# A change to a kernel

A Trainium2 kernel in raw Bass for eight cores. Each change is traced through the code before it is run; then its result is given, and at the end why.

## The inputs

From the reference program:

~~~python
kernel_name = 'mk_sandwich_d1_jaxref_1024_69ee8c'
def setup_inputs(seed: int = 0):
    np.random.seed(seed)
    _w = jnp.asarray
    def _L0_attn_setup():
        import jax, jax.numpy as jnp
        import numpy as np
        B, S, D = (1, 4096, 1024)
        H, W = (16, 512)
        HD = D // H
        key = jax.random.key(seed)
        k1, k2, k3 = jax.random.split(key, 3)
        x = jax.random.normal(k1, (B, S, D), dtype=jnp.float32)
        w_qkv = jax.random.normal(k2, (D, 3 * D), dtype=jnp.float32) * 0.02
        w_out = jax.random.normal(k3, (D, D), dtype=jnp.float32) * 0.02
        return {'x': x, 'w_qkv': w_qkv, 'w_out': w_out}
    _L0_attn_in = _L0_attn_setup()
    def _L0_ffn_setup():
        import jax, jax.numpy as jnp
        import numpy as np
        B, S, D = (1, 2048, 1024)
        I = 2048
        E = 8
        K = 2
        LIMIT = 7.0
        ALPHA = 1.702
        EPS = 1e-05
        def _swiglu(h):
            x_glu = jnp.minimum(h[..., ::2], LIMIT)
            x_lin = jnp.clip(h[..., 1::2], -LIMIT, LIMIT)
            return x_glu * jax.nn.sigmoid(ALPHA * x_glu) * (x_lin + 1.0)
        def _moe(t, gate_w, gate_b, mlp1_w, mlp1_b, mlp2_w, mlp2_b):
            T = t.shape[0]
            logits = t @ gate_w + gate_b
            top_v, top_i = jax.lax.top_k(logits, K)
            probs = jax.nn.softmax(top_v, axis=-1)
            w = jnp.zeros((T, E), t.dtype).at[jnp.arange(T)[:, None], top_i].set(probs)
            def body(acc, ew):
                w1, b1, w2, b2, we = ew
                h = _swiglu(t @ w1 + b1)
                y = h @ w2 + b2
                return (acc + we[:, None] * y, None)
            acc0 = jnp.zeros((T, t.shape[1]), t.dtype)
            acc, _ = jax.lax.scan(body, acc0, (mlp1_w, mlp1_b, mlp2_w, mlp2_b, w.T))
            return acc
        key = jax.random.key(seed)
        ks = jax.random.split(key, 4)
        s = 0.02
        return {'x': jax.random.normal(ks[0], (B, S, D), jnp.float32), 'norm_scale': jnp.ones((D,), jnp.float32), 'gate_w': jax.random.normal(ks[1], (D, E), jnp.float32) * s, 'gate_b': jnp.zeros((E,), jnp.float32), 'mlp1_w': jax.random.normal(ks[2], (E, D, 2 * I), jnp.float32) * s, 'mlp1_b': jnp.zeros((E, 2 * I), jnp.float32), 'mlp2_w': jax.random.normal(ks[3], (E, I, D), jnp.float32) * s, 'mlp2_b': jnp.zeros((E, D), jnp.float32)}
    _L0_ffn_in = _L0_ffn_setup()
    _d = {
        "L0_attn_x": _L0_attn_in["x"],
        "L0_attn_w_qkv": _L0_attn_in["w_qkv"],
        "L0_attn_w_out": _L0_attn_in["w_out"],
        "L0_ffn_norm_scale": _L0_ffn_in["norm_scale"],
        "L0_ffn_gate_w": _L0_ffn_in["gate_w"],
        "L0_ffn_gate_b": _L0_ffn_in["gate_b"],
        "L0_ffn_mlp1_w": _L0_ffn_in["mlp1_w"],
        "L0_ffn_mlp1_b": _L0_ffn_in["mlp1_b"],
        "L0_ffn_mlp2_w": _L0_ffn_in["mlp2_w"],
        "L0_ffn_mlp2_b": _L0_ffn_in["mlp2_b"],
    }
    _x0 = _d["L0_attn_x"]
    _d["L0_attn_x"] = jax.random.normal(jax.random.fold_in(jax.random.key(seed), 1), (8, 2048, 1024), dtype=_x0.dtype)
    del _x0
    return _d
~~~

## The kernel

This version passes the check below. Parts that the changes do not touch are left out, as marked.

~~~python
import numpy as np
import concourse.bass as bass
import concourse.mybir as mybir
from concourse.bass_utils import run_bass_kernel_spmd
from concourse.bass import ds
from concourse.alu_op_type import AluOpType as OP
from contextlib import ExitStack
F32 = mybir.dt.float32
BF16 = mybir.dt.bfloat16
I32 = mybir.dt.int32
AF = mybir.ActivationFunctionType
AX = mybir.AxisListType
S, D, H, HD, W = 2048, 1024, 16, 64, 512
C = S // W
NT = S // 128
KC = D // 128
E, IH = 8, 2048
HC = IH // 128
U, NP = 4, 2
UW, DW = KC * 1024, 4 * D
B = 128
NB = 39
assert NB == E + (2 * S - 1) // B
NU = NB * U
NTH = S // B
SKIP = 1 << 20
# ... lines 27 to 37 left out
def schedule():
# ... lines 39 to 63 left out
    for g in range(C * KC + 2):
# ... lines 65 to 103 left out
        for i, kind in enumerate(kinds):
            group(g + t0 + i * w, g + t0 + (i + 1) * w, *kind)
            add(g + t0 + (i + 1) * w, {"qp": "qevict", "kp": "kevict", "v": "vevict", "o": "oevict"}[kind[0]], *kind[1:])
# ... lines 107 to 122 left out
def build_nc():
    nc = bass.Bass("TRN2", target_bir_lowering=False, detect_race_conditions=False)
    x_d = nc.dram_tensor("x", [S, D], F32, kind="ExternalInput")
    wqkv_d = nc.dram_tensor("wqkv", [D, 3 * D], F32, kind="ExternalInput")
    wout_d = nc.dram_tensor("wout", [D, D], F32, kind="ExternalInput")
# ... lines 128 to 139 stand in the diff
    x1_d = nc.dram_tensor("x1", [S, D], F32)
    es = ExitStack()
    def sb(n, sh, dt):
        return es.enter_context(nc.sbuf_tensor(n, sh, dt))
    def sem(n):
        return es.enter_context(nc.semaphore(n))
    gwt = sb("gwt", [128, KC * E], F32)
    gbt = sb("gbt", [128, E], F32)
    idf = sb("idf", [128, 128], F32)
    idb = sb("idb", [128, 128], BF16)
    ust = sb("ust", [128, 128], BF16)
    onesb = sb("onesb", [128, 128], BF16)
    cdesc = sb("cdesc", [128, E], F32)
# ... lines 153 to 159 stand in the diff
    icol = sb("icol", [128, 1], F32)
    mark = sb("mark", [128, 8], F32)
    par_in, xl_in, xr_in = sem("par_in"), [sem(f"xl{i}_in") for i in range(4)], [sem("xr0_in"), sem("xr1_in")]
    wv_in, wqk_in, wo_in = [sem("wv0_in"), sem("wv1_in")], [sem("wqk0_in"), sem("wqk1_in")], sem("wo_in")
    iota_ok, const_ok = sem("iota_ok"), sem("const_ok")
    x1_st, wbf_st = [sem("x10_st"), sem("x11_st")], [sem(f"wbf{i}_st") for i in range(E)]
    lnvar, lninv, t1_ok, t1T_mm, t1f_ok = sem("lnvar"), sem("lninv"), sem("t1_ok"), sem("t1T_mm"), sem("t1f_ok")
    v_mm, v_ok, qp_mm, qp_ok, kp_mm, kp_ok = sem("v_mm"), sem("v_ok"), sem("qp_mm"), sem("qp_ok"), sem("kp_mm"), sem("kp_ok")
    sc_mm, mx_ok, hl_ok, hlT_mm, hlc_ok = sem("sc_mm"), sem("mx_ok"), sem("hl_ok"), sem("hlT_mm"), sem("hlc_ok")
    shr_in = [sem("shr0_in"), sem("shr1_in")]
    k_mm, p_ok, av_mm, rc_ok, ao_ok = sem("k_mm"), sem("p_ok"), sem("av_mm"), sem("rc_ok"), sem("ao_ok")
    o_mm, oe_ok, ovar, oinv, x1_ok = sem("o_mm"), sem("oe_ok"), sem("ovar"), sem("oinv"), sem("x1_ok")
    esA = ExitStack()
    def sA(n, sh, dt):
        return esA.enter_context(nc.sbuf_tensor(n, sh, dt))
    def pA(n):
        return esA.enter_context(nc.psum_tensor(n, [128, 512], F32))
# ... lines 177 to 189 left out
    xre = sA("xre", [128, 2 * D], F32)
# ... lines 191 to 209 left out
    def sp_attn(e):
        e.dma_start(out=gwt[:, :], in_=gw_d[:, :]).then_inc(par_in, 16)
        e.dma_start(out=gbt[:, :], in_=gb_d[:, :]).then_inc(par_in, 16)
        for what, *a in ORDER:
# ... lines 214 to 219 left out
            elif what == "shiftcopy":
# ... lines 221 to 227 left out
            elif what == "xr":
                c, j = a
                tt = 4 * c + j
                if tt >= 2:
                    e.wait_ge(x1_st[j % 2], 16 * (tt // 2))
                e.dma_start(out=xre[:, (j % 2) * D:(j % 2 + 1) * D],
                            in_=x_d[tt * 128:(tt + 1) * 128, :]).then_inc(xr_in[j % 2], 16)
            elif what == "x1s":
# ... lines 236 to 238 left out
                e.dma_start(out=x1_d[tt * 128:(tt + 1) * 128, :],
                            in_=xre[:, (j % 2) * D:(j % 2 + 1) * D]).then_inc(x1_st[j % 2], 16)
    def pool_attn(e):
        e.iota(icol[:, :], [[0, 1]], channel_multiplier=1,
               allow_small_or_imprecise_dtypes=True).then_inc(iota_ok, 1)
        e.iota(irow[:, :], [[1, 128]], channel_multiplier=0,
               allow_small_or_imprecise_dtypes=True).then_inc(iota_ok, 1)
        e.iota(cdesc[:, :], [[-1, E]], base=E, channel_multiplier=0,
               allow_small_or_imprecise_dtypes=True).then_inc(iota_ok, 1)
        e.iota(cthr[:, :], [[B, NTH]], channel_multiplier=0,
               allow_small_or_imprecise_dtypes=True).then_inc(iota_ok, 1)
        e.iota(cle[:, :], [[1, E], [-1, E]], channel_multiplier=0,
# ... lines 251 to 257 stand in the diff
        for b in range(40):
            op = e.memset(cpow[:, b:b + 1], float(1 << (b % 20)) if b < NB else 0.0)
        op.then_inc(iota_ok, 1)
# ... lines 261 to 267 left out
                e.dma_start(out=wdst[:, :, m + h * 512:m + (h + 1) * 512],
                            in_=wsrc[:, :, m + h * 512:m + (h + 1) * 512]).then_inc(wqk_in[h], 16)
# ... lines 270 to 277 stand in the diff
    def dve_attn(e):
        e.wait_ge(iota_ok, 9)
        e.tensor_scalar(mqb[:, :], irow[:, :], icol[:, :], NEG, OP.is_gt, OP.mult)
        e.tensor_scalar(mkb[:, :], irow[:, :], icol[:, :], NEG, OP.is_lt, OP.mult)
        e.tensor_scalar(idf[:, :], irow[:, :], icol[:, :], None, OP.is_equal)
# ... lines 283 to 294 left out
        for what, *a in ORDER:
# ... lines 296 to 307 left out
            elif what == "lnapply":
# ... lines 309 to 316 left out
            elif what == "t1evict":
# ... lines 318 to 321 left out
            elif what == "kevict":
# ... lines 323 to 330 left out
            elif what == "q":
# ... lines 332 to 334 left out
                e.tensor_reduce(mxv[:, 8 * (g % 2) + n:8 * (g % 2) + n + 1], psS[:, klo:512 + 128 * (n % 4 + 1)],
                                AX.X, OP.max).then_inc(mx_ok, 1)
# ... lines 337 to 379 left out
    def act_attn(e):
        for what, *a in ORDER:
# ... lines 382 to 404 left out
            elif what == "vevict":
                c, half, j = a
                e.wait_ge(v_mm, 8 * c + 4 * half + j + 1)
                if c >= 2:
                    e.wait_ge(av_mm, KCUM[KC * (c - 1) + 4 * half + 4])
                dst = vbuf[c % 2][:, (j * KC + 4 * half) * 192:(j * KC + 4 * half + 4) * 192].rearrange("p (u w) -> p u w", w=192)
                src = psP[1][:, :].rearrange("p (u h w) -> p u h w", h=2, w=64)
                e.copy(dst[:, :, 0:64], src[:, :, 0, :])
                e.copy(dst[:, :, 128:192], src[:, :, 1, :]).then_inc(v_ok, 1)
# ... lines 414 to 439 left out
    def pe_attn(e):
        e.wait_ge(const_ok, 1)
        last = {}
        for what, *a in ORDER:
# ... lines 444 to 454 left out
            elif what in ("qp", "kp"):
                g, kc = a
# ... lines 457 to 468 left out
            elif what == "v":
                c, half, j, kc = a
                if kc == 0:
# ... lines 472 to 474 left out
                    e.wait_ge(wv_in[half], 16)
# ... lines 476 to 517 left out
            elif what == "shiftT":
# ... lines 519 to 522 left out
            elif what == "k":
# ... lines 524 to 539 left out
            elif what == "av":
# ... lines 541 to 561 left out
    esA.close()
    esB = ExitStack()
# ... lines 564 to 578 stand in the diff
    o += 2 * 2048
    xfm = [at(f"xfm{i}", [128, KC * B], BF16, o + i * 2048) for i in range(2)]
    o += 2 * 2048
# ... lines 582 to 604 stand in the diff
        o += -(-(4 if dt != BF16 else 2) * w // 32) * 32
        return t
    o, scr, scr_end = scr, o, o
# ... lines 608 to 621 stand in the diff
    assert o <= scr_end, (o, scr_end)
# ... lines 623 to 629 stand in the diff
    psU = [esB.enter_context(nc.psum_tensor(f"psU{i}", [128, 1024], F32)) for i in range(2)]
    psV = [esB.enter_context(nc.psum_tensor(f"psV{i}", [128, 512], F32)) for i in range(2)]
    psY = esB.enter_context(nc.psum_tensor("psY", [128, 1024], F32))
    ns_in, xst_ok, xri_ok, xv2_ok, xsi_ok = sem("ns_in"), sem("xst_ok"), sem("xri_ok"), sem("xv2_ok"), sem("xsi_ok")
    xs_ok, q_ok, t2_ok, xn_ok, qT_mm, qTa_ok, qTb_ok, g_mm = (sem("xs_ok"), sem("q_ok"), sem("t2_ok"), sem("xn_ok"), sem("qT_mm"),
                                                             sem("qTa_ok"), sem("qTb_ok"), sem("g_mm"))
    gd_ok, ge_ok, mb_ok, rank_mm, oh_ok, lst_mm, idx_ok = (sem("gd_ok"), sem("ge_ok"), sem("mb_ok"), sem("rank_mm"), sem("oh_ok"),
                                                          sem("lst_mm"), sem("idx_ok"))
# ... lines 638 to 644 stand in the diff
                                                          sem("dn_mm"), sem("ye_ok"), sem("yw_ok"))
    zt_st = sem("zt_st")
    x1_in, z_in = [sem(f"x1{i}_in") for i in range(C)], [sem(f"z{i}_in") for i in range(NT)]
    zv_ok, zi_ok, zm_ok, zn_ok, out_ok, out_st = sem("zv_ok"), sem("zi_ok"), sem("zm_ok"), sem("zn_ok"), sem("out_ok"), sem("out_st")
    def b8(t, n=NT):
        return t.unsqueeze(2).broadcast_to([128, n, E])
# ... lines 651 to 656 left out
    def sp_moe(e):
        for i in range(2):
            e.wait_ge(x1_st[i], 8 * NT)
        for cc in range(C):
            e.dma_start(out=xres[:, cc * 4 * D:(cc + 1) * 4 * D].rearrange("p (t d) -> p t d", d=D),
                        in_=x1_d[cc * W:(cc + 1) * W, :].rearrange("(t p) d -> p t d", p=128)).then_inc(x1r_in[cc], 16)
        e.dma_start(out=nsb[:, :], in_=ns_d[0:1, :].broadcast_to([128, D])).then_inc(ns_in, 16)
        for tt in range(NT):
            e.wait_ge(t2_ok, tt + 1)
            e.dma_start(out=t2_d[tt * 128:(tt + 1) * 128, :], in_=t2r[tt % 2][:, :]).then_inc(t2_st[tt % 2], 16)
            e.wait_ge(xn_ok, tt + 1)
# ... lines 668 to 676 stand in the diff
            e.dma_start(out=zin[tt][:, :], in_=zt_d[tt * 128:(tt + 1) * 128, :]).then_inc(z_in[tt], 16)
        for tt in range(NT):
            e.wait_ge(out_ok, tt + 1)
# ... lines 680 to 686 stand in the diff
        def tokens(b):
            e.indirect_dma_start(out=xtm[b % 2][:, :], out_offset=None, in_=t2_d[:, :],
                                 in_offset=bass.IndirectOffsetOnAxis(ap=gidx[:, b:b + 1], axis=0)).then_inc(xtm_in[b % 2], 16)
        def add_rows(b):
            e.wait_ge(yw_ok, b + 1)
            if b >= 1:
# ... lines 693 to 747 stand in the diff
            e.wait_ge(zn_ok, tt + 1)
            e.tensor_tensor(x1b[tt][:, :], x1b[tt][:, :], zin[tt][:, :], OP.add).then_inc(out_ok, 1)
    def pe_moe(e):
        for tt in range(NT):
# ... lines 752 to 755 left out
            for kc in range(KC):
                tr = e.transpose(psU[tt % 2][:, kc * 128:(kc + 1) * 128], qb[tt % 2][:, kc * 128:(kc + 1) * 128], idf[:, :])
# ... lines 758 to 765 left out
        for tt in range(NT):
# ... lines 767 to 769 left out
        for i in range(2 * NT):
            mm = e.matmul(psY[:, 512:512 + 6 * NB], ohr[:, i * 128:(i + 1) * 128], rhs[:, i * 6 * NB:(i + 1) * 6 * NB],
# ... lines 772 to 791 stand in the diff
                pe_hT(e, n - 1)
            if n % U == 1 and n // U + 1 < NB:
                pe_xT(e, n // U + 1)
    def pe_gate(e, tt):
        e.wait_ge(qTa_ok, tt + 1)
        e.wait_ge(qTb_ok, tt + 1)
        for kc in range(KC):
            mm = e.matmul(psV[0][:, tt * E:(tt + 1) * E], qT[tt % 2][:, kc * 128:(kc + 1) * 128],
                          gwt[:, kc * E:(kc + 1) * E], start=(kc == 0), stop=(kc == KC - 1))
        mm.then_inc(g_mm, 1)
    def pe_xT(e, b):
# ... lines 803 to 807 left out
            e.wait_ge(idx_ok, 1)
        for kc in range(KC):
# ... lines 810 to 830 stand in the diff
        e.wait_ge(h_ok, m + 1)
        if k >= 2:
# ... lines 833 to 836 left out
    def pe_down(e, m):
        b, u = divmod(m, U)
        e.wait_ge(tev_ok, turn_h(m) + 1)
        e.wait_ge(dn_in[u // 2], 16 * (b + 1))
        if u == 0 and b >= 1:
            e.wait_ge(ye_ok, b)
        for c in range(4):
            for t in range(2):
                mm = e.matmul(psY[:, t * 512:(t + 1) * 512], hf[m % 2][:, c * B:(c + 1) * B],
                              wdn[u // 2][:, u % 2 * DW + c * D + t * 512:u % 2 * DW + c * D + (t + 1) * 512],
                              start=(u == 0 and c == 0), stop=(u == U - 1 and c == 3))
        mm.then_inc(dn_mm, 1)
    def act_moe(e):
# ... lines 850 to 858 left out
        for tt in range(NT):
            e.wait_ge(q_ok, tt + 1)
            if tt >= 2:
                e.wait_ge(t2_st[tt % 2], 16 * (tt // 2))
            e.activation(t2r[tt % 2][:, :], qb[tt % 2][:, :], AF.Copy, scale=sm["ss"][:, tt:tt + 1]).then_inc(t2_ok, 1)
# ... lines 864 to 866 left out
            e.copy(qT[tt % 2][:, 512:1024], psU[tt % 2][:, 512:1024]).then_inc(qTb_ok, 1)
            if tt >= 2:
                e.wait_ge(xn_st[tt % 2], 16 * (tt // 2))
            e.activation(xnr[tt % 2][:, :], xres[:, tt * D:(tt + 1) * D], AF.Identity, scale=xrr[:, tt:tt + 1],
                         bias=xmr[:, tt:tt + 1]).then_inc(xn_ok, 1)
        e.wait_ge(gd_ok, 1)
        e.activation(sm["dd"][:, :], sm["dd"][:, :], AF.Exp).then_inc(ge_ok, 1)
        act_xfm(e, 0)
        for n in range(NU + 1):
            b, u = divmod(n, U)
            if n < NU:
                e.wait_ge(g_ok, n + 1)
                e.activation(gt[n % 2][:, :], gt[n % 2][:, :], AF.Silu, scale=ALPHA).then_inc(su_ok, 1)
# ... lines 880 to 890 left out
        for tt in range(NT):
# ... lines 892 to 898 left out
    def act_norm(e, tt):
        e.wait_ge(zm_ok, tt + 1)
        e.activation(zin[tt][:, :], zin[tt][:, :], AF.Identity, scale=frr[:, tt:tt + 1],
                     bias=fmr[:, tt:tt + 1]).then_inc(zn_ok, 1)
# ... lines 903 to 908 left out
    def dve_moe(e):
        s = {n: t[:, :] for n, t in sm.items()}
        for tt in range(NT):
# ... lines 912 to 916 left out
        for tt in range(NT):
# ... lines 918 to 931 left out
        for tt in range(NT + 1):
# ... lines 933 to 938 left out
            if tt >= 1:
# ... lines 940 to 942 left out
                e.tensor_copy(qT[(tt - 1) % 2][:, 0:512], psU[(tt - 1) % 2][:, 0:512]).then_inc(qTa_ok, 1)
# ... lines 944 to 962 left out
        e.tensor_reduce(s["mx2"], lg, AX.X, OP.max)
        e.drain()
        e.tensor_tensor(s["dd"], s["mx2"], s["mx"], OP.subtract).then_inc(gd_ok, 1)
        e.tensor_tensor(ky2, lg, b8(s["mx2"]), OP.is_ge)
# ... lines 967 to 969 left out
        e.tensor_reduce(s["kx2"], ky2, AX.X, OP.max)
        e.drain()
        e.tensor_tensor(oh2, ky2, b8(s["kx2"]), OP.is_equal)
# ... lines 973 to 976 left out
        e.tensor_scalar(s["dd"], s["dd"], 1.0, None, OP.add)
# ... lines 978 to 982 left out
        e.tensor_copy(whi[:, :], s["wgt"])
        e.drain()
        e.tensor_tensor(s["wrem"], s["wgt"], whi[:, :], OP.subtract)
        e.drain()
        e.tensor_copy(wmi[:, :], s["wrem"])
        e.drain()
        e.tensor_tensor(s["wrem"], s["wrem"], wmi[:, :], OP.subtract)
        e.drain()
        e.tensor_copy(wlo[:, :], s["wrem"])
        e.wait_ge(rank_mm, 1)
        e.tensor_copy(s["ne"], psY[:, 0:E])
        e.drain()
        e.tensor_tensor(nk8[:, :].rearrange("p (e j) -> p e j", j=NTH), s["ne"].unsqueeze(2).broadcast_to([128, E, NTH]),
                        cthr[:, :].unsqueeze(1).broadcast_to([128, E, NTH]), OP.is_gt)
        e.drain()
        e.tensor_reduce(s["nbk"], nk8[:, :].rearrange("p (e j) -> p e j", j=NTH), AX.X, OP.add)
        e.drain()
        e.tensor_tensor(v8(sm["nkm"]), v8(cle), s["nbk"].unsqueeze(1).broadcast_to([128, E, E]), OP.mult)
        e.drain()
        e.tensor_reduce(s["incl"], v8(sm["nkm"]), AX.X, OP.add)
# ... lines 1003 to 1006 left out
        e.scalar_tensor_tensor(v8(sm["pp"]), s["bas"].unsqueeze(1).broadcast_to([128, NT, E]), float(B),
                               v8(psV[1][:, 0:NT * E]), OP.mult, OP.add)
        e.drain()
        e.tensor_tensor(s["oh1"], s["oh1"], s["pp"], OP.mult)
        e.tensor_tensor(s["oh2"], s["oh2"], s["pp"], OP.mult)
        e.drain()
        e.tensor_reduce(s["pf"][:, 0:NT], oh1, AX.X, OP.add)
        e.tensor_reduce(s["pf"][:, NT:2 * NT], oh2, AX.X, OP.add)
        e.drain()
        e.tensor_copy(posi[:, :], s["pf"])
# ... lines 1017 to 1019 left out
        e.tensor_scalar(rowi[:, :], posi[:, :], 127, None, OP.bitwise_and)
        e.drain()
        e.tensor_copy(s["bf"], blki[:, :])
        e.tensor_copy(s["rf"], rowi[:, :])
        e.drain()
        NI = 2 * NT
        e.tensor_tensor(ohr[:, :].rearrange("p (i r) -> p i r", r=128), s["rf"].unsqueeze(2).broadcast_to([128, NI, 128]),
                        irow[:, :].unsqueeze(1).broadcast_to([128, NI, 128]), OP.is_equal)
        part = rhs[:, :].rearrange("p (i k b) -> p i k b", k=6, b=NB)
        at_b = part[:, :, 2, :]
        e.tensor_tensor(at_b, s["bf"].unsqueeze(2).broadcast_to([128, NI, NB]),
                        cblk[:, :].unsqueeze(1).broadcast_to([128, NI, NB]), OP.is_equal)
        e.drain()
        e.tensor_scalar(part[:, :, 0, :], at_b, icol[:, :], None, OP.mult)
        e.tensor_tensor(part[:, :, 1, :], at_b, ctt[:, :].unsqueeze(2).broadcast_to([128, NI, NB]), OP.mult)
        for k, w in ((3, whi), (4, wmi), (5, wlo)):
            e.tensor_tensor(part[:, :, k, :], at_b, w[:, :].unsqueeze(2).broadcast_to([128, NI, NB]), OP.mult)
# ... lines 1037 to 1039 left out
        e.tensor_tensor(v8(sm["bc8"]), b8(s["bm"], NB), s["incl"].unsqueeze(1).broadcast_to([128, NB, E]), OP.is_ge)
        e.drain()
        e.tensor_reduce(s["ebf"], v8(sm["bc8"]), AX.X, OP.add)
        e.memset(s["skp"][:, 0:1], 0.0)
        e.drain()
        e.tensor_tensor(s["skp"][:, 1:NB], s["ebf"][:, 1:NB], s["ebf"][:, 0:NB - 1], OP.is_equal)
        e.drain()
        e.tensor_scalar(s["skp"], s["skp"], float(SKIP), None, OP.mult)
# ... lines 1048 to 1059 stand in the diff
        e.tensor_copy(dni[:, :], dnf[:, :])
        e.wait_ge(lst_mm, 1)
        e.tensor_copy(s["lst"], psY[:, 512:512 + 6 * NB])
# ... lines 1063 to 1069 left out
        e.tensor_scalar(l6[:, 4, :], s["emp"], float(S), None, OP.mult)
# ... lines 1071 to 1075 left out
        e.drain()
        e.tensor_copy(sidx[:, :], s["tokf"])
        e.drain().then_inc(idx_ok, 1)
# ... lines 1079 to 1132 stand in the diff
            if n >= 2:
                e.wait_ge(hT_mm, n - 1)
            e.drain()
# ... lines 1136 to 1141 stand in the diff
            e.wait_ge(z_in[tt], 16)
            e.bn_stats(fst[:, 12 * tt:12 * tt + 6], z[:, 0:512])
            e.bn_stats(fst[:, 12 * tt + 6:12 * tt + 12], z[:, 512:1024])
# ... lines 1145 to 1150 left out
        dve_mean(e, NT - 1)
    def dve_mean(e, tt):
# ... lines 1153 to 1158 stand in the diff
        if b >= 1:
            e.wait_ge(zt_st, 16 * b)
        for t in range(2):
            op = e.scalar_tensor_tensor(ysb[:, t * 512:(t + 1) * 512], psY[:, t * 512:(t + 1) * 512],
                                        1.0 / ALPHA, b2bc[:, t * 512:(t + 1) * 512], OP.mult, OP.add)
# ... lines 1164 to 1174 left out
def _host_layout(L0_attn_x, L0_attn_w_qkv, L0_attn_w_out, L0_ffn_norm_scale,
                 L0_ffn_gate_w, L0_ffn_gate_b, L0_ffn_mlp1_w, L0_ffn_mlp1_b,
                 L0_ffn_mlp2_w, L0_ffn_mlp2_b):
    f = np.ascontiguousarray
    x = np.asarray(L0_attn_x, dtype=np.float32)
    w1 = np.asarray(L0_ffn_mlp1_w, np.float32)
    w2 = np.asarray(L0_ffn_mlp2_w, np.float32)
    b1 = np.asarray(L0_ffn_mlp1_b, np.float32)
    def cols(a):
# ... lines 1184 to 1190 stand in the diff
        "wout": f(np.asarray(L0_attn_w_out, np.float32)),
        "ns": f(np.asarray(L0_ffn_norm_scale, np.float32).reshape(1, D)),
# ... lines 1193 to 1201 stand in the diff
def kernel(**inputs):
    x, shared = _host_layout(**inputs)
    if "nc" not in _CACHE:
        _CACHE["nc"] = build_nc()
    nc = _CACHE["nc"]
    in_maps = [dict(shared, x=np.ascontiguousarray(x[b])) for b in range(8)]
    res = run_bass_kernel_spmd(nc, in_maps, core_ids=list(range(8)))
    return np.stack([np.asarray(res.results[b]["y"], np.float32) for b in range(8)], axis=0)
~~~

## The check

Each version is built for the chip and then run in the instruction-level simulator with its race detector on. The run must end, and the outputs must be finite and agree with the reference within bounds. A version can fail by a data race, a semaphore race, a deadlock, NaN or inf, wrong values, a read of memory that it has not written, or a refusal by the build. The simulator fills memory that was never written with NaN and refuses most reads of bytes that still belong to an earlier tile.

## Change 1, to the kernel above

~~~diff
--- before.py
+++ after.py
@@ -128,12 +128,13 @@
     ns_d = nc.dram_tensor("ns", [1, D], F32, kind="ExternalInput")
     gw_d = nc.dram_tensor("gatew", [128, KC * E], F32, kind="ExternalInput")
     gb_d = nc.dram_tensor("gateb", [128, E], F32, kind="ExternalInput")
-    wup_d = nc.dram_tensor("wup", [E * U * 128, UW], F32, kind="ExternalInput")
+    wua_d = nc.dram_tensor("wua", [E * NP * 128, UW], F32, kind="ExternalInput")
+    wuc_d = nc.dram_tensor("wuc", [E * NP * 128, UW], F32, kind="ExternalInput")
     wdn_d = nc.dram_tensor("wdn", [E * NP * 128, 2 * DW], F32, kind="ExternalInput")
-    b1_d = nc.dram_tensor("b1", [E * 2, 2 * 1024], F32, kind="ExternalInput")
+    b1_d = nc.dram_tensor("b1", [E, U * 1024], F32, kind="ExternalInput")
     b2_d = nc.dram_tensor("b2", [E, D], F32, kind="ExternalInput")
     y_d = nc.dram_tensor("y", [S, D], F32, kind="ExternalOutput")
-    wub_d = nc.dram_tensor("wub", [E * U * 128, UW], BF16)
+    wub_d = nc.dram_tensor("wub", [E * NP * 128, UW], BF16)
     wdb_d = nc.dram_tensor("wdb", [E * NP * 128, 2 * DW], BF16)
     t2_d = nc.dram_tensor("t2", [S, D], BF16)
     zt_d = nc.dram_tensor("zt", [S + B, D], F32)
@@ -153,7 +154,7 @@
     cthr = sb("cthr", [128, NTH], F32)
     cle = sb("cle", [128, E * E], F32)
     cblk = sb("cblk", [128, NB], F32)
-    cpj = sb("cpj", [128, U], F32)
+    cpj = sb("cpj", [128, NP], F32)
     cpow = sb("cpow", [128, 40], F32)
     ctt = sb("ctt", [128, 2 * NT], F32)
     irow = sb("irow", [128, 128], F32)
@@ -251,7 +252,7 @@
                allow_small_or_imprecise_dtypes=True).then_inc(iota_ok, 1)
         e.iota(cblk[:, :], [[1, NB]], channel_multiplier=0,
                allow_small_or_imprecise_dtypes=True).then_inc(iota_ok, 1)
-        e.iota(cpj[:, :], [[128, U]], channel_multiplier=1,
+        e.iota(cpj[:, :], [[128, NP]], channel_multiplier=1,
                allow_small_or_imprecise_dtypes=True).then_inc(iota_ok, 1)
         e.iota(ctt[:, :], [[0, 2], [1, NT]], channel_multiplier=0,
                allow_small_or_imprecise_dtypes=True).then_inc(iota_ok, 1)
@@ -270,8 +271,8 @@
         e.dma_start(out=woutb[:, :].rearrange("p (k m) -> p k m", k=KC),
                     in_=wout_d[:, :].rearrange("(k p) m -> p k m", p=128)).then_inc(wo_in, 16)
         for i in range(E):
-            r0, r1 = i * NP * 128, i * U * 128
-            e.dma_start(out=wub_d[r1:r1 + U * 128, :], in_=wup_d[r1:r1 + U * 128, :],
+            r0 = i * NP * 128
+            e.dma_start(out=wub_d[r0:r0 + NP * 128, :], in_=wua_d[r0:r0 + NP * 128, :],
                         max_dma_last_dim=8192).then_inc(wbf_st[i], 16)
             e.dma_start(out=wdb_d[r0:r0 + NP * 128, :], in_=wdn_d[r0:r0 + NP * 128, :],
                         max_dma_last_dim=8192).then_inc(wbf_st[i], 16)
@@ -564,15 +565,16 @@
     def at(n, sh, dt, off):
         return nc.alloc_sbuf_tensor_at(n, sh, dt, offset=off)
     base = nc.lookup_mloc(mark.name).addr + 32
-    wupd = at("wupd", [128, 2 * U * UW], BF16, base)
-    o = base + 4 * U * UW
+    wupa = [at(f"wupa{u}", [128, UW], BF16, base + u * 2 * UW) for u in range(NP)]
+    o = base + NP * 2 * UW
     wdn = [at(f"wdn{j}", [128, 2 * DW], BF16, o + j * 4 * DW) for j in range(NP)]
     dn0 = o
     o += NP * 4 * DW
-    b1bc = at("b1bc", [128, U * 1024], F32, o)
-    xnr = [at(f"xnr{i}", [128, D], F32, o + i * 4096) for i in range(2)]
-    t2r = [at(f"t2r{i}", [128, D], BF16, o + 8192 + i * 2048) for i in range(2)]
-    o += U * 4096
+    wupc = at("wupc", [128, 2 * NP * UW], BF16, o)
+    spare = o + NP * 2 * UW
+    o += 2 * NP * 2 * UW
+    b1bc = [at(f"b1bc{i}", [128, U * 1024], F32, o + i * 4096 * U) for i in range(2)]
+    o += 2 * 4096 * U
     b2bc = at("b2bc", [128, D], F32, o)
     o += 4096
     xtm = [at(f"xtm{i}", [128, D], BF16, o + i * 2048) for i in range(2)]
@@ -582,23 +584,28 @@
     scr = o
     gt = [at(f"gt{i}", [128, 512], F32, o + i * 2048) for i in range(2)]
     o += 2 * 2048
-    lt = at("lt", [128, 512], F32, o)
-    o += 2048
+    lt = [at(f"lt{i}", [128, 512], F32, o + i * 2048) for i in range(2)]
+    o += 4096
     ht = [at(f"ht{i}", [128, 512], BF16, o + i * 1024) for i in range(2)]
     o += 2 * 1024
     hf = [at(f"hf{i}", [128, 4 * B], BF16, o + i * 1024) for i in range(2)]
     o += 2 * 1024
     ysb = at("ysb", [128, D], F32, o)
     o += 4096
-    half = base + 2 * U * UW
-    xres = at("xres", [128, NT * D], F32, half)
+    xres = at("xres", [128, NT * D], F32, spare)
     qb = [at(f"qb{i}", [128, D], F32, dn0 + i * 4096) for i in range(2)]
     qT = [at(f"qT{i}", [128, D], F32, dn0 + 8192 + i * 4096) for i in range(2)]
     nsb = at("nsb", [128, D], F32, dn0 + 16384)
-    ohr = at("ohr", [128, 2 * NT * 128], BF16, half)
-    rhs = at("rhs", [128, 2 * NT * 6 * NB], BF16, half + 8192)
-    x1b = [at(f"x1b{i}", [128, D], F32, base + i * 4096) for i in range(NT)]
-    zin = [at(f"zin{i}", [128, D], F32, half + i * 4096) for i in range(NT)]
+    t2r = [at(f"t2r{i}", [128, D], BF16, dn0 + 20480 + i * 2048) for i in range(2)]
+    xnr = [at(f"xnr{i}", [128, D], F32, dn0 + 24576 + i * 4096) for i in range(2)]
+    ohr = at("ohr", [128, 2 * NT * 128], BF16, spare)
+    rhs = at("rhs", [128, 2 * NT * 6 * NB], BF16, spare + 8192)
+    x1_at = [spare + i * 4096 for i in range(8)] + [spare + 32768 + 16384 + i * 4096 for i in range(4)] + \
+        [base + i * 4096 for i in range(4)]
+    z_at = [base + 16384 + i * 4096 for i in range(4)] + [dn0 + 32768 + i * 4096 for i in range(8)] + \
+        [dn0 + i * 4096 for i in range(4)]
+    x1b = [at(f"x1b{i}", [128, D], F32, x1_at[i]) for i in range(NT)]
+    zin = [at(f"zin{i}", [128, D], F32, z_at[i]) for i in range(NT)]
     def keep(n, w, dt):
         nonlocal o
         t = at(n, [128, w], dt, o)
@@ -608,14 +615,13 @@
     sm = {}
     for n, w in (("st6", NT * 12), ("mv", NT * 2), ("va", NT), ("rr", NT), ("vr", NT), ("ss", NT),
                  ("lg", NT * E), ("oh1", NT * E), ("oh2", NT * E), ("ky", NT * E), ("ky2", NT * E), ("mx", NT), ("kx", NT),
-                 ("mx2", NT), ("kx2", NT), ("dd", NT), ("pp", NT * E), ("pf", 2 * NT), ("bf", 2 * NT), ("rf", 2 * NT), ("ne", E),
+                 ("mx2", NT), ("kx2", NT), ("dd", NT), ("pp", NT * E), ("sk2", NB), ("chg", 40), ("cvs", NB * NP), ("pf", 2 * NT), ("bf", 2 * NT), ("rf", 2 * NT), ("ne", E),
                  ("nkm", E * E), ("nbk", E), ("incl", E), ("bas", E), ("tot", 1), ("bm", NB), ("bc8", NB * E), ("pq", NB * E),
-                 ("ebf", NB), ("skp", NB), ("wr", NB), ("nb", NB), ("kk", NB), ("par", 40), ("msk", 40), ("m2", 2), ("b2f", NB), ("wrem", 2 * NT), ("wgt", 2 * NT),
+                 ("ebf", NB), ("skp", NB), ("wr", NB), ("nb", NB), ("kk", NB), ("msk", 40), ("m2", 2), ("b2f", NB), ("wrem", 2 * NT), ("wgt", 2 * NT),
                  ("lst", 6 * NB), ("tokf", NB), ("emp", NB)):
         sm[n] = keep(n, w, F32)
     nk8 = keep("nk8", E * NTH, F32)
-    dnf, b1f = keep("dnf", NB * NP, F32), keep("b1f", NB * 2, F32)
-    ebi = keep("ebi", NB, I32)
+    dnf, b1f = keep("dnf", NB * NP, F32), keep("b1f", NB, F32)
     whi, wmi, wlo = keep("whi", 2 * NT, BF16), keep("wmi", 2 * NT, BF16), keep("wlo", 2 * NT, BF16)
     mb = keep("mb", NT * E, BF16)
     posi, blki, rowi = keep("posi", 2 * NT, I32), keep("blki", 2 * NT, I32), keep("rowi", 2 * NT, I32)
@@ -623,7 +629,7 @@
     o = scr
     fst, fmv, frr, fmr = keep("fst", NT * 12, F32), keep("fmv", NT * 2, F32), keep("frr", NT, F32), keep("fmr", NT, F32)
     o = scr_end
-    dni, upi, mski, b1i, b2i = keep("dni", NB * NP, I32), keep("upi", NB * 2 * U, I32), keep("mski", 2, I32), keep("b1i", NB * 2, I32), keep("b2i", NB, I32)
+    dni, sti, mski, b1i, b2i = keep("dni", NB * NP, I32), keep("sti", NB * NP, I32), keep("mski", 2, I32), keep("b1i", NB, I32), keep("b2i", NB, I32)
     gidx, sidx, wsl = keep("gidx", NB, I32), keep("sidx", NB, I32), keep("wsl", NB, F32)
     xmv, xrr, xmr = keep("xmv", 2 * NT, F32), keep("xrr", NT, F32), keep("xmr", NT, F32)
     assert o <= SB_END
@@ -638,7 +644,7 @@
     t2_st, xn_st = [sem("t20_st"), sem("t21_st")], [sem("xn0_st"), sem("xn1_st")]
     x1r_in = [sem(f"x1r{i}_in") for i in range(C)]
     b1_in, b2_in = [sem("b10_in"), sem("b11_in")], sem("b2_in")
-    up_in, dn_in, nxt_ok = [sem(f"up{u}_in") for u in range(U)], [sem(f"dn{j}_in") for j in range(NP)], sem("nxt_ok")
+    up_in, st_in, cp_ok, dn_in, nxt_ok = [sem(f"up{u}_in") for u in range(U)], [sem(f"st{j}_in") for j in range(NP)], sem("cp_ok"), [sem(f"dn{j}_in") for j in range(NP)], sem("nxt_ok")
     xtm_in = [sem(f"xtm{i}_in") for i in range(2)]
     xT_mm, hT_mm, tev_ok = sem("xT_mm"), sem("hT_mm"), sem("tev_ok")
     up_mm, g_ok, l_ok, su_ok, h_ok, dn_mm, ye_ok, yw_ok = (sem("up_mm"), sem("g_ok"), sem("l_ok"), sem("su_ok"), sem("h_ok"),
@@ -668,9 +674,11 @@
             e.dma_start(out=zt_d[tt * 128:(tt + 1) * 128, :], in_=xnr[tt % 2][:, :]).then_inc(xn_st[tt % 2], 16)
         for tt in range(NT):
             if tt == 0:
-                e.wait_ge(up_mm, (NB - 1) * U)
-            if tt % 4 == 0:
-                e.wait_ge(up_in[tt // 4], 16 + 32 * (NB - 1))
+                e.wait_ge(cp_ok, NP * (NB - 1))
+            elif tt == 8:
+                e.wait_ge(l_ok, (NB - 1) * U)
+            elif tt == 12:
+                e.wait_ge(up_mm, (NB - 1) * U + 1)
             e.dma_start(out=x1b[tt][:, :], in_=x1_d[tt * 128:(tt + 1) * 128, :]).then_inc(x1_in[tt // 4], 16)
         e.wait_ge(zt_st, 16 * NB)
         for tt in range(NT):
@@ -680,7 +688,7 @@
             e.dma_start(out=y_d[tt * 128:(tt + 1) * 128, :], in_=x1b[tt][:, :]).then_inc(out_st, 16)
         e.wait_ge(out_st, 16 * NT)
     def pool_moe(e):
-        up_most, dn_most, b1_most, b2_most = e.to_reg(E * U * 128 - 1), e.to_reg(E * NP * 128 - 1), e.to_reg(2 * E - 1), e.to_reg(E - 1)
+        w_most, b_most = e.to_reg(E * NP * 128 - 1), e.to_reg(E - 1)
         def fetch(dst, table, idx, most, done):
             e.indirect_dma_start(out=dst, out_offset=None, in_=table[:, :], in_offset=bass.IndirectOffsetOnAxis(ap=idx, axis=0),
                                  bounds_check=most, oob_is_err=False).then_inc(done, 16)
@@ -693,55 +701,61 @@
                 e.wait_ge(zt_st, 16 * b)
             e.indirect_dma_start(out=zt_d[:, :], out_offset=bass.IndirectOffsetOnAxis(ap=sidx[:, b:b + 1], axis=0),
                                  in_=ysb[:, :], in_offset=None, compute_op=OP.add).then_inc(zt_st, 16)
-        def ahead(b, u):
-            e.wait_ge(up_mm, b * U + u + 1)
-            e.wait_ge(up_in[u], 16 + 32 * b)
-            for p in range(2):
-                v = (2 * b + p) * U + u
-                fetch(wupd[:, (p * U + u) * UW:(p * U + u + 1) * UW], wub_d, upi[:, v:v + 1], up_most, up_in[u])
+        def stage(t, j):
+            fetch(wupc[:, (NP + j) * UW:(NP + j + 1) * UW], wuc_d, sti[:, NP * t + j:NP * t + j + 1], w_most, st_in[j])
+        for i in range(2):
+            e.wait_ge(x1_st[i], 8 * NT)
+        for j in range(NP):
+            e.dma_start(out=wupc[:, j * UW:(j + 1) * UW], in_=wuc_d[j * 128:(j + 1) * 128, :],
+                        max_dma_last_dim=8192).then_inc(up_in[NP + j], 16)
         e.wait_ge(wbf_st[0], 32)
-        for u in range(U):
-            e.dma_start(out=wupd[:, u * UW:(u + 1) * UW], in_=wub_d[u * 128:(u + 1) * 128, :]).then_inc(up_in[u], 16)
+        for u in range(NP):
+            e.dma_start(out=wupa[u][:, :], in_=wub_d[u * 128:(u + 1) * 128, :]).then_inc(up_in[u], 16)
         e.wait_ge(g_mm, NT)
+        for i in range(2):
+            e.wait_ge(t2_st[i], 8 * NT)
+            e.wait_ge(xn_st[i], 8 * NT)
         for j in range(NP):
             e.dma_start(out=wdn[j][:, :], in_=wdb_d[j * 128:(j + 1) * 128, :]).then_inc(dn_in[j], 16)
         e.wait_ge(xn_ok, NT)
-        for i in range(2):
-            e.wait_ge(t2_st[i], 8 * NT)
-            e.wait_ge(xn_st[i], 8 * NT)
-        for h in range(2):
-            e.dma_start(out=b1bc[:, h * 2048:(h + 1) * 2048],
-                        in_=b1_d[h:h + 1, :].broadcast_to([128, 2048])).then_inc(b1_in[h], 16)
+        e.dma_start(out=b1bc[0][:, :], in_=b1_d[0:1, :].broadcast_to([128, U * 1024])).then_inc(b1_in[0], 16)
         e.dma_start(out=b2bc[:, :], in_=b2_d[0:1, :].broadcast_to([128, D])).then_inc(b2_in, 16)
         e.wait_ge(idx_ok, 1)
         tokens(0)
         tokens(1)
         e.wait_ge(nxt_ok, 1)
+        for j in range(NP):
+            stage(0, j)
         for b in range(NB):
             nb = b + 1
-            if 1 < nb < E:
+            if 1 <= nb < E:
                 e.wait_ge(wbf_st[nb], 32)
             if b + 2 < NB:
                 e.wait_ge(xT_mm, b + 1)
                 tokens(b + 2)
             if nb < NB:
-                ahead(b, 0)
-                ahead(b, 1)
-                e.wait_ge(l_ok, b * U + 2)
-                fetch(b1bc[:, 0:2048], b1_d, b1i[:, 2 * nb:2 * nb + 1], b1_most, b1_in[0])
+                if b >= 1:
+                    e.wait_ge(l_ok, b * U)
+                fetch(b1bc[nb % 2][:, :], b1_d, b1i[:, nb:nb + 1], b_most, b1_in[nb % 2])
+                e.wait_ge(up_mm, b * U + 1)
+                fetch(wupa[0][:, :], wub_d, dni[:, NP * nb:NP * nb + 1], w_most, up_in[0])
             if b >= 1:
                 e.wait_ge(dn_mm, b * U)
-                fetch(wdn[1][:, :], wdb_d, dni[:, NP * b + 1:NP * b + 2], dn_most, dn_in[1])
+                fetch(wdn[1][:, :], wdb_d, dni[:, NP * b + 1:NP * b + 2], w_most, dn_in[1])
+            if nb < NB:
+                e.wait_ge(up_mm, b * U + 2)
+                fetch(wupa[1][:, :], wub_d, dni[:, NP * nb + 1:NP * nb + 2], w_most, up_in[1])
+            if b >= 1:
                 add_rows(b - 1)
                 e.wait_ge(ye_ok, b)
-                fetch(b2bc[:, :], b2_d, b2i[:, b:b + 1], b2_most, b2_in)
+                fetch(b2bc[:, :], b2_d, b2i[:, b:b + 1], b_most, b2_in)
             if nb < NB:
-                ahead(b, 2)
                 e.wait_ge(dn_mm, b * U + 2)
-                fetch(wdn[0][:, :], wdb_d, dni[:, NP * nb:NP * nb + 1], dn_most, dn_in[0])
-                ahead(b, 3)
-                e.wait_ge(l_ok, b * U + 4)
-                fetch(b1bc[:, 2048:4096], b1_d, b1i[:, 2 * nb + 1:2 * nb + 2], b1_most, b1_in[1])
+                fetch(wdn[0][:, :], wdb_d, dni[:, NP * nb:NP * nb + 1], w_most, dn_in[0])
+                if nb + 1 < NB:
+                    for j in range(NP):
+                        e.wait_ge(cp_ok, NP * b + j + 1)
+                        stage(nb, j)
         add_rows(NB - 1)
         for tt in range(NT):
             e.wait_ge(x1_in[tt // 4], 64)
@@ -772,20 +786,9 @@
                           start=(i == 0), stop=(i == 2 * NT - 1))
         mm.then_inc(lst_mm, 1)
         pe_xT(e, 0)
-        e.wait_ge(nxt_ok, 1)
-        masks = [nc.values_load(mski[0:1, i:i + 1], engines=[mybir.EngineType.PE], min_val=0, max_val=(1 << 20) - 1,
-                                skip_runtime_bounds_check_because="20 bits summed from zeros and ones") for i in range(2)]
         for n in range(NU + 2):
-            if n % U == 0 and n < NU:
-                b = n // U
-                bits = masks[b // 20] >> (b % 20) if b % 20 else masks[b // 20]
-                odd = bits & 1
-                side = odd * (U * UW)
             if n < NU:
-                pe_up(e, n, side)
-                if n % U == U - 1:
-                    for x in ([bits] if b % 20 else []) + [odd, side]:
-                        e.free_register(e.to_reg(x))
+                pe_up(e, n)
             if n >= 2:
                 pe_down(e, n - 2)
             if 1 <= n <= NU:
@@ -810,21 +813,24 @@
             tr = e.transpose(psV[k % 2][:, :].bitcast(BF16)[:, kc * 128:(kc + 1) * 128],
                              xtm[b % 2][:, kc * 128:(kc + 1) * 128], idb[:, :])
         tr.then_inc(xT_mm, 1)
-    def pe_up(e, n, side):
+    def pe_up(e, n):
         b, u = divmod(n, U)
         if u == 0:
             e.wait_ge(tev_ok, turn_x(b) + 1)
-        e.wait_ge(up_in[u], 16 + 32 * b)
+        if u < NP:
+            e.wait_ge(up_in[u], 16 * (b + 1))
+        elif b == 0:
+            e.wait_ge(up_in[u], 16)
+        else:
+            e.wait_ge(cp_ok, NP * (b - 1) + u - NP + 1)
+        w = wupa[u] if u < NP else wupc
+        w0 = 0 if u < NP else (u - NP) * UW
         if n >= 2:
             e.wait_ge(l_ok, n - 1)
         for g in range(2):
             for kc in range(KC):
-                shift = u * UW + kc * 1024 + g * 512
-                at_w = side + shift
                 mm = e.matmul(psU[n % 2][:, g * 512:(g + 1) * 512], xfm[b % 2][:, kc * B:(kc + 1) * B],
-                              wupd[:, ds(at_w, 512)], start=(kc == 0), stop=(kc == KC - 1))
-                for x in ([at_w] if shift else []) + [at_w * 2, at_w * 2 + base]:
-                    e.free_register(e.to_reg(x))
+                              w[:, w0 + kc * 1024 + g * 512:w0 + kc * 1024 + (g + 1) * 512], start=(kc == 0), stop=(kc == KC - 1))
         mm.then_inc(up_mm, 1)
     def pe_hT(e, m):
         k = turn_h(m)
@@ -1048,12 +1054,12 @@
         e.drain()
         e.scalar_tensor_tensor(s["wr"], s["ebf"], float(NP * 128), s["skp"], OP.mult, OP.add)
         e.tensor_tensor(s["b2f"], s["ebf"], s["skp"], OP.add)
-        bh = b1f[:, :].rearrange("p (b h) -> p b h", h=2)
-        e.scalar_tensor_tensor(bh[:, :, 0], s["ebf"], 2.0, s["skp"], OP.mult, OP.add)
-        e.drain()
-        e.tensor_scalar(bh[:, :, 1], bh[:, :, 0], 1.0, None, OP.add)
+        e.memset(s["sk2"][:, 0:2], 0.0)
+        e.tensor_tensor(s["sk2"][:, 2:NB], s["ebf"][:, 2:NB], s["ebf"][:, 0:NB - 2], OP.is_equal)
+        e.drain()
+        e.scalar_tensor_tensor(b1f[:, :], s["sk2"], float(SKIP), s["ebf"], OP.mult, OP.add)
         e.tensor_tensor(dnf[:, :].rearrange("p (b j) -> p b j", j=NP), s["wr"].unsqueeze(2).broadcast_to([128, NB, NP]),
-                        cpj[:, 0:NP].unsqueeze(1).broadcast_to([128, NB, NP]), OP.add)
+                        cpj[:, :].unsqueeze(1).broadcast_to([128, NB, NP]), OP.add)
         e.tensor_copy(b2i[:, :], s["b2f"])
         e.drain()
         e.tensor_copy(b1i[:, :], b1f[:, :])
@@ -1079,54 +1085,48 @@
         eq = v8(sm["bc8"])
         per_e = irow[:, 0:E].unsqueeze(1).broadcast_to([128, NB, E])
         e.tensor_tensor(eq, b8(s["ebf"], NB), per_e, OP.is_equal)
-        e.tensor_copy(ebi[:, :], s["ebf"])
-        e.memset(s["par"][:, NB:40], 0.0)
-        e.drain()
-        e.tensor_scalar(ebi[:, :], ebi[:, :], 1, None, OP.bitwise_and)
+        e.memset(s["chg"][:, NB:40], 0.0)
+        e.tensor_scalar(s["chg"][:, 0:NB], s["skp"], -1.0 / SKIP, 1.0, OP.mult, OP.add)
+        e.drain()
         e.tensor_tensor(v8(sm["pq"]), eq, s["nbk"].unsqueeze(1).broadcast_to([128, NB, E]), OP.mult)
         e.tensor_tensor(eq, eq, s["bas"].unsqueeze(1).broadcast_to([128, NB, E]), OP.mult)
-        e.drain()
-        e.tensor_copy(s["par"][:, 0:NB], ebi[:, :])
+        e.tensor_tensor(s["msk"], s["chg"], cpow[:, :], OP.mult)
+        e.drain()
         e.tensor_reduce(s["nb"], v8(sm["pq"]), AX.X, OP.add)
         e.tensor_reduce(s["kk"], eq, AX.X, OP.add)
-        e.drain()
-        e.tensor_tensor(s["msk"], s["par"], cpow[:, :], OP.mult)
+        e.tensor_reduce(s["m2"], s["msk"].rearrange("p (i b) -> p i b", b=20), AX.X, OP.add)
+        e.drain()
+        e.tensor_copy(mski[:, :], s["m2"])
         e.tensor_tensor(s["kk"], cblk[:, :], s["kk"], OP.subtract)
         e.drain()
-        e.tensor_reduce(s["m2"], s["msk"].rearrange("p (i b) -> p i b", b=20), AX.X, OP.add)
         e.tensor_scalar(s["kk"], s["kk"], -4.0, None, OP.mult)
         e.drain()
-        e.tensor_copy(mski[:, :], s["m2"])
-        s["cv"], s["cw"], upf = s["bc8"][:, 0:NB * U], s["bc8"][:, NB * U:2 * NB * U], s["pq"]
-        cv, cw = [s[n].rearrange("p (b u) -> p b u", u=U) for n in ("cv", "cw")]
-        for u in range(U):
-            e.scalar_tensor_tensor(cv[:, :, u], s["nb"], float(u), s["kk"], OP.mult, OP.add)
+        s["cv"], s["cw"] = s["bc8"][:, 0:NB * NP], s["bc8"][:, NB * NP:2 * NB * NP]
+        cv, cw = [s[n].rearrange("p (b j) -> p b j", j=NP) for n in ("cv", "cw")]
+        for j in range(NP):
+            e.scalar_tensor_tensor(cv[:, :, j], s["nb"], float(2 + j), s["kk"], OP.mult, OP.add)
         e.drain()
         e.tensor_scalar(s["cw"], s["cv"], 4.0, None, OP.is_ge)
+        e.tensor_scalar(s["kk"], s["ebf"], float(NP * 128), float(NP * 128 + SKIP), OP.mult, OP.add)
         e.drain()
         e.scalar_tensor_tensor(s["cv"], s["cv"], 0.0, s["cw"], OP.is_ge, OP.subtract)
-        e.tensor_scalar(s["kk"], s["ebf"], float(U * 128), float(U * 128 + SKIP), OP.mult, OP.add)
-        e.tensor_scalar(s["msk"][:, 0:NB], s["par"][:, 0:NB], -1.0, 1.0, OP.mult, OP.add)
-        e.drain()
-        up4 = upf.rearrange("p (b q u) -> p b q u", q=2, u=U)
-        for p, w in ((0, "par"), (1, "msk")):
-            e.tensor_tensor(up4[:, :, p, :], cv, s[w][:, 0:NB].unsqueeze(2).broadcast_to([128, NB, U]), OP.mult)
-        e.tensor_tensor(cw, s["kk"].unsqueeze(2).broadcast_to([128, NB, U]),
-                        cpj[:, :].unsqueeze(1).broadcast_to([128, NB, U]), OP.add)
-        e.drain()
-        for p in range(2):
-            e.scalar_tensor_tensor(up4[:, :, p, :], up4[:, :, p, :], -float(SKIP), cw, OP.mult, OP.add)
-        e.drain()
-        e.tensor_copy(upi[:, :], upf)
+        e.drain()
+        e.tensor_tensor(cw, s["kk"].unsqueeze(2).broadcast_to([128, NB, NP]),
+                        cpj[:, :].unsqueeze(1).broadcast_to([128, NB, NP]), OP.add)
+        e.drain()
+        e.scalar_tensor_tensor(s["cv"], s["cv"], -float(SKIP), s["cw"], OP.mult, OP.add)
+        e.drain()
+        e.tensor_copy(sti[:, :], s["cv"])
         e.drain().then_inc(nxt_ok, 1)
+        masks = [nc.values_load(mski[0:1, i:i + 1], engines=[mybir.EngineType.DVE], min_val=0, max_val=(1 << 20) - 1,
+                                skip_runtime_bounds_check_because="20 bits summed from zeros and ones") for i in range(2)]
         for n in range(NU):
             b, u = divmod(n, U)
-            ps, g, l = psU[n % 2], gt[n % 2], lt
+            ps, g, l = psU[n % 2], gt[n % 2], lt[n % 2]
             e.wait_ge(up_mm, n + 1)
-            e.wait_ge(b1_in[u // 2], 16 * (b + 1))
-            e.tensor_tensor(g[:, :], ps[:, 0:512], b1bc[:, u * 1024:u * 1024 + 512], OP.add).then_inc(g_ok, 1)
-            e.drain()
-            e.scalar_tensor_tensor(l[:, :], ps[:, 512:1024], 1.0, b1bc[:, u * 1024 + 512:(u + 1) * 1024], OP.add, OP.add).then_inc(l_ok, 1)
+            e.wait_ge(b1_in[b % 2], 16 * (b // 2 + 1))
+            e.tensor_tensor(g[:, :], ps[:, 0:512], b1bc[b % 2][:, u * 1024:u * 1024 + 512], OP.add).then_inc(g_ok, 1)
+            e.scalar_tensor_tensor(l[:, :], ps[:, 512:1024], 1.0, b1bc[b % 2][:, u * 1024 + 512:(u + 1) * 1024], OP.add, OP.add).then_inc(l_ok, 1)
             e.drain()
             e.tensor_scalar(l[:, :], l[:, :], 1.0 - LIMIT, 1.0 + LIMIT, OP.max, OP.min)
             e.wait_ge(su_ok, n + 1)
@@ -1136,6 +1136,15 @@
             e.scalar_tensor_tensor(ht[n % 2][:, :], g[:, :], CSAT, l[:, :], OP.min, OP.mult).then_inc(h_ok, 1)
             if u == 1 and b >= 1:
                 dve_y(e, b - 1)
+            if u == 2 and b + 1 < NB:
+                bits = masks[(b + 1) // 20] >> ((b + 1) % 20) if (b + 1) % 20 else masks[(b + 1) // 20]
+                new = bits & 1
+                away = new * (NP * UW)
+            if u >= 2 and b + 1 < NB:
+                dve_home(e, b + 1, u - NP, away)
+            if u == 3 and b + 1 < NB:
+                for x in ([bits] if (b + 1) % 20 else []) + [new, away]:
+                    e.free_register(e.to_reg(x))
         dve_y(e, NB - 1)
         for tt in range(NT):
             z = zin[tt]
@@ -1153,6 +1162,13 @@
         e.wait_ge(zi_ok, tt + 1)
         e.scalar_tensor_tensor(fmr[:, tt:tt + 1], fmv[:, 2 * tt:2 * tt + 1], -1.0, frr[:, tt:tt + 1],
                                OP.mult, OP.mult).then_inc(zm_ok, 1)
+    def dve_home(e, t, j, away):
+        e.wait_ge(st_in[j], 16 * t)
+        e.drain()
+        src = away + j * UW
+        e.tensor_copy(wupc[:, j * UW:(j + 1) * UW], wupc[:, ds(src, UW)]).then_inc(cp_ok, 1)
+        for x in ([src] if j else []) + [src * 2, src * 2 + nc.lookup_mloc(wupc.name).addr]:
+            e.free_register(e.to_reg(x))
     def dve_y(e, b):
         e.wait_ge(dn_mm, (b + 1) * U)
         e.wait_ge(b2_in, 16 * (b + 1))
@@ -1184,7 +1200,7 @@
         return a.reshape(E, KC, 128, U, 512).transpose(0, 3, 2, 1, 4)
     def bias(a):
         return a.reshape(E, U, 512)
-    wup = np.stack([cols(w1[:, :, 0::2]), cols(w1[:, :, 1::2])], axis=4).reshape(E * U * 128, UW)
+    wup = np.stack([cols(w1[:, :, 0::2]), cols(w1[:, :, 1::2])], axis=4).reshape(E, U, 128, UW)
     wdn = w2.reshape(E, U, 4, 128, D).transpose(0, 1, 3, 2, 4).reshape(E, NP, 2, 128, DW).transpose(0, 1, 3, 2, 4).reshape(E * NP * 128, 2 * DW)
     shared = {
         "wqkv": f(np.asarray(L0_attn_w_qkv, np.float32)),
@@ -1193,9 +1209,10 @@
         "gatew": f(np.asarray(L0_ffn_gate_w, np.float32).reshape(KC, 128, E)
                    .transpose(1, 0, 2).reshape(128, KC * E)),
         "gateb": f(np.tile(np.asarray(L0_ffn_gate_b, np.float32)[None, :], (128, 1))),
-        "wup": f(wup),
+        "wua": f(wup[:, 0:NP].reshape(E * NP * 128, UW)),
+        "wuc": f(wup[:, NP:U].reshape(E * NP * 128, UW)),
         "wdn": f(wdn),
-        "b1": f(np.stack([bias(b1[:, 0::2]), bias(b1[:, 1::2])], axis=2).reshape(E * 2, 2048)),
+        "b1": f(np.stack([bias(b1[:, 0::2]), bias(b1[:, 1::2])], axis=2).reshape(E, U * 1024)),
         "b2": f(np.asarray(L0_ffn_mlp2_b, np.float32)),
     }
     return x, shared
~~~

### Trace

1. Hunks in order.
- `wup` splits into `wua` (units 0,1) and `wuc` (units 2,3). `b1` becomes [8, 4096], and `wub` holds only `wua`.
- `cpj` narrows to NP columns, in both the tensor and the iota.
- The casts in `pool_attn` use `wua_d`.
- SBUF map: `wupa[0..1]`, `wdn`, `wupc` (home half and staging half), two `b1bc`, two `lt`, and new places for `xres`, `t2r`, `xnr`, `ohr`, `rhs`, `x1b`, `zin`.
- `sm` gains `sk2`, `chg`, `cvs` and loses `par`. `ebi` goes, and `sti` replaces `upi`.
- Semaphores `st_in[2]` and `cp_ok` are new.
- SP waits before the `x1b` loads change.
- The Pool order is rewritten with `stage`.
- PE loses its registers and its `nxt_ok` wait, and `pe_up` waits on `cp_ok`.
- DVE computes `b1f`, `chg` and `sti`, loads the masks, loses a drain between g and l, and gains `dve_home`.
- The host layout follows.

2. Space. Old: 131072 + 32768 + 16384 = 180224. New: 32768 + 32768 + 65536 + 32768 = 163840. `lt` adds 2048, so the total shrinks. The scratch window grows by 2048. Its contents gain 160 + 160 + 320 and lose 160 (`par`), 160 (`b1f`) and 160 (`ebi`), a net 160. Both asserts gain slack.

3. Overlays, relative to base. `wupa` 0–32768, `wdn` 32768–65536, `wupc` home 65536–98304, staging 98304–131072, `b1bc` 131072–163840. `xres` is 98304–163840. `qb`, `qT`, `nsb`, `t2r`, `xnr` fill dn0+0 to dn0+32768 exactly, and `ohr` + `rhs` end at spare+23168. Nothing from the norm phase touches `wupa` or the home half, so the early Pool loads meet only attention bytes. `wait_ge(x1_st[i], 8 * NT)` is 128 = 8 stores × 16, so those loads follow the last store.

4. Does the `wdn` load clobber live data? It waits on `g_mm` 16, `t2_st` 128 and `xn_st` 128. These mean that the gates have read `qT` and that the stores have read `t2r` and `xnr`. The `t2` activations that read `qb` precede their stores. `b1bc[0]` lies over `xres` rows 8–11 and follows `xn_ok` 16. `b1bc[1]` and staging are first written after `nxt_ok`, hence after `lst_mm`, when `ohr` and `rhs` are finished with.

5. Host and indices. Row e*256 + j*128 + p is used by `wua`, `wuc` and `wdn`, and `wr + cpj` gives it, plus SKIP when the expert repeats. The bound 2047 drops the skips. `b1` is (E, U, 2, 512), which matches `u * 1024` and `+512`. `b1f` skips only if `ebf[b] == ebf[b-2]`, the block that last filled the same buffer; blocks 0 and 1 have flag 0.

6. `sti` by hand with nb = 4. j=0: cv = 8 − 4k lies in [0,4) at k=2. j=1: 12 − 4k, at k=3. nb=5: 10 − 4k gives 2 and 15 − 4k gives 3. nb=1: k=0 for both. Each fires once, before the expert ends. The index is then (e+1)*256 + 128j + p. For e=7 it is at least 2048 and is dropped. For trailing blocks `ebf` stays that of the last real block, k is at least nb and cv negative, so no fetch. The first such block copies the home half onto itself, and its rows carry no token.

7. In-place vector chain. `chg` is drained before `msk`, `msk` before `m2`, and `m2` before `mski`. `kk` is overwritten only after a drain following the cv writes. `cv` and `cw` take 156 of the 312 elements of `bc8`, after its reads. The sums stay exact in fp32.

8. `dve_home`, t=1, j=0, at DVE n=2. `up_mm` ≥ 3 means PE has read home unit 0 of block 0, and `st_in[0]` ≥ 16 is stage 0. The copy gives `cp_ok` = 1, and `pe_up` at b=1, u=2 waits for 2*0+0+1 = 1. At t=20, j=1: `cp_ok` 40, and PE waits 2*19+1+1 = 40. Last, t=38: 76. `stage(nb, j)` waits `NP*b + j + 1`, the copy for block nb itself. If nothing is new, src equals dst exactly; the Trainium skill's SBUF-to-SBUF two-port hazard concerns partial overlap, and the two patterns coincide. If new, src reaches 16384 + 8192 + 8192 = 32768, the width of `wupc`.

9. Can these block each other? Home(b+1,0) at DVE 4b+2 needs stage(b,0), issued at the end of Pool trip b−1 after `dn_mm` 4(b−1)+2 and `cp_ok` 2(b−1)+1, both from work in block b−1. In trip b, `wupa[1]` waits behind `dn_mm` 4b. PE reaches down(4b−1) at n=4b+1, after an up needing only weights issued in trip b−1. Then `ye_ok` b comes from DVE at u=1. No cycle appears.

10. `wupa[u]`: trip b waits `up_mm` 4b+1 or 4b+2, and PE waits 16(b+1). One fetch per semaphore is in flight, so counts do not mix. `b1_in[b%2]` ≥ 16(b//2+1): b=0→16, b=1→16, b=2→32, b=38→320. Its fetch waits `l_ok` 4b, the end of block b−1 in that buffer.

11. The removed drain. Does `l_ok` still cover the g read of `psU` and `b1bc`? Both run on the vector queue, which the Trainium skill's PSUM page calls strict FIFO; the g op was issued first and writes another tile. `lt` now alternates. The drain before the in-place clamp remains.

12. PE lost `nxt_ok`. Could PE overwrite `psY` while `lst` is being copied? `pe_down(0)` needs hT(0), which needs `h_ok` from DVE, after that copy. `pe_up(0)` writes `psU`, whose evictions preceded the gates. `hf` lies in scratch but is written only after h. Scratch is safe.

13. SP tail. `cp_ok` 76 frees staging for `x1b[0..7]`, and every stage fetch was observed by DVE (38 stages, 16*38). `l_ok` 152 ends block 37, the last user of `b1bc[1]`. `up_mm` 153 is unit 0 of block 38, the last read of `wupa[0]`. The `zin` places follow `zt_st` 16*39, when all matmuls have ended.

14. Is the mask load on DVE ordered? `mski` is written by DVE, followed by several drains, the last carrying `nxt_ok`. There is no semaphore wait before the register load. The Trainium skill says a drain waits for the engine to go idle, but does not say that a sequencer load stays behind it. This is a residual doubt, though many drains separate the two. Register frees mirror the PE form: `src` is freed only for j=1, and `new` and `away` at u=3.

15. Staging fetches cast fp32 to bf16 in an indirect Pool DMA. The DMA page of the Trainium skill allows casts on the Pool queue. Rows are 32 KiB. `wuc` is an input, so there is no write to wait for. `wbf_st[nb]` is awaited for nb = 1..7, and the expert of block nb is at most nb.

16. Weighing: no fault is found. The riskiest new access is `dve_home` overwriting the home half. It is closed by `e.wait_ge(up_mm, n + 1)` on one side and by the `cp_ok` waits in `pe_up` and before `stage` on the other. Remaining doubts are the mask load behind a drain and the builder's handling of the casting indirect fetch. The forecast is a pass.

Verdict before the run: it passes the check (chance of passing: 82 in 100).

### Result

The version passed the check. It also gave the right result on a Trainium2 chip.

## Why change 1 passed

A near version failed with a data race:

~~~text
RaceCondition: Single-core race (core 0)
WRITE(wupc_8727) without proper synchronization with prior op READ(xre) that updates x10_st to 128, but this WRITE only waited on x10_st >= 112. Both are SDMA packets (numbered per (queue, engine) ring, over the whole run, in the order their producers registered them): prior is packets on HWDGE queue of SP (qSPDynamicHW) engines 0,1,2,3,4,5,6,7,8,9,10,11,12,13,14,15 (#112 on engine 0); current is packets on SWDGE queue 0 (qPoolDynamic) engines 0,1,2,3,4,5,6,7,8,9,10,11,12,13,14,15 (#24 on engine 0): different DMA queues, and nothing but a waited semaphore orders packets across queues. Remedy:  [cut]
[cut]
~~~

From that version to this one:

~~~diff
--- before.py
+++ after.py
@@ -704,4 +704,6 @@
         def stage(t, j):
             fetch(wupc[:, (NP + j) * UW:(NP + j + 1) * UW], wuc_d, sti[:, NP * t + j:NP * t + j + 1], w_most, st_in[j])
+        for i in range(2):
+            e.wait_ge(x1_st[i], 8 * NT)
         for j in range(NP):
             e.dma_start(out=wupc[:, j * UW:(j + 1) * UW], in_=wuc_d[j * 128:(j + 1) * 128, :],
~~~

The riskiest spot is the first load of the home half of `wupc`. `pool_moe` issues it on the Pool queue while the last stores of `xre` may still be reading on the SP queue. It reads the input `wuc_d`, so it needs no cast wait, and `e.wait_ge(g_mm, NT)` comes later. What protects it is `for i in range(2): e.wait_ge(x1_st[i], 8 * NT)`: 16 tiles alternate over two semaphores, 8 stores of 16 each, so 128 means that every store has finished reading.

The near version lacks exactly these two lines. Its message names WRITE(wupc) against READ(xre), which brings x10_st to 128, with only 112 waited. So the eighth store on that semaphore was unordered. The 112 likely comes from SP's `e.wait_ge(x1_st[j % 2], 16 * (tt // 2))` at tile 14. The message gives the deciding rule: only a waited semaphore orders packets across queues. The Trainium skill's DMA page says the same.

In the earlier kernel, `wupd` was loaded early at other offsets, and the `wdn` load above it waited for `g_mm`, which follows SP's own 128 wait. That `xre` lay outside the early range there is likely; its address is not printed.

The trace in hindsight. The forecast was right. Step 3 decided it: it tied the early Pool loads to attention bytes and closed them with 8 stores × 16 = 128, the value in the near version's message. The maps (163840 bytes), the copy counts 40 and 76, and the SP thresholds 76, 152 and 153 all agree. Steps 6 and 15 silently rest on every expert owning at least one block. An expert that owned no block would break "the next expert is e+1" and "the expert of block nb is at most nb". Step 3 did not rest on the unprinted place of `xre`: the wait for 128 comes before the first load wherever it lies. The result settles step 14's mask load and step 15's casting indirect fetch, for this run in both the simulator and the chip.

To carry over. When a change moves a DMA destination onto bytes of an earlier phase, list the other queue's DMAs that still read or write those bytes and check that the issuing engine waits for their full completion count, here 128 and not 112, itself or through an engine that has waited for it, before the first load.
